# A change to a kernel

A Trainium2 kernel in raw Bass. Each change is traced through the code before it is run; then its result is given, and at the end why.

## The inputs

From the reference program:

~~~python
kernel_name = 'mk_metaformer_d1_conv_nchw1024_r2_adc235'
~~~

The reference program's inputs, by name, type and shape:

~~~text
x: float32 [4, 512, 24, 24]
L0_conv_global_token: float32 [1, 1, 128]
L0_conv_in_proj_w: float32 [512, 128]
L0_conv_conv_w: float32 [256, 4]
L0_conv_conv_b: float32 [256]
L0_conv_x_proj_w: float32 [40, 256]
L0_conv_dt_proj_w: float32 [256, 8]
L0_conv_dt_proj_b: float32 [256]
L0_conv_A_log: float32 [256, 16]
L0_conv_D: float32 [256]
L0_conv_out_proj_w: float32 [128, 256]
L0_ffn_memory_tokens: float32 [256, 128, 512]
L0_ffn_memory_router: float32 [512, 256]
~~~

## The kernel

This version passes the check below. Parts that the changes do not touch are left out, as marked.

~~~python
from contextlib import ExitStack
import concourse.bass as bass
from concourse import mybir
from concourse.bass import ds
F32 = mybir.dt.float32
BF16 = mybir.dt.bfloat16
U32 = mybir.dt.uint32
ACT = mybir.ActivationFunctionType
ALU = mybir.AluOpType
P = 128
BATCH, DIM, HH, WW = 4, 512, 24, 24
Q = DIM // P
HALVES = 2
NS = 16
RANK = 8
TAPS = 4
HIST = TAPS - 1
ROWS = 4
CHUNKS = HH // ROWS
TOK = ROWS * WW
T = TOK * Q
UNITS = CHUNKS * BATCH
SLOT = HIST + T
TOPK = 8
MEM, MT = 256, 128
BC = 2 * NS
PARTS = 3
DTROW = PARTS * BC
XROWS = DTROW + RANK
XP_M = XROWS
NEG_LIMIT = -44.0
EPS_C, EPS_T = 1e-6, 1e-5
LOG_C, LOG_D, LOG_G, LOG_H = 0.34222454, 1.83313539, 0.33814541, 1.75319741 ** 2
POOL_STATES = (3, 5, 7, 9, 11)
NPOOL = len(POOL_STATES)
NDVE = NS - NPOOL
HRING, MRING, CRING = 8, 4, 4
LAG = 3
GRP = 4
STAGES_PER_UNIT = NS + NPOOL
def dve_index(n):
    return sum(1 for m in range(n) if m not in POOL_STATES)
def pool_index(n):
    return POOL_STATES.index(n)
def staged(s):
    return [("B", s + 3)] * (s + 3 in POOL_STATES) + [("C", s + 2)]
def stage_index(kind, n):
    order = [("C", 0), ("C", 1)] + [use for s in range(NS - 2) for use in staged(s)]
    return order.index((kind, n))
def build(nc, x, tok, w_in, conv_w, conv_b, xp_w, dt_w, dt_b, a_log, dvec, op_w, mem, router, out):
    ctx = ExitStack()
    with ctx:
        def sb(name, shape, dt=F32):
            return ctx.enter_context(nc.sbuf_tensor(name, shape, dt))
        def sem(name):
            return ctx.enter_context(nc.semaphore(name))
        X = sb("X", [P, UNITS * T])
        XN = sb("XN", [P, (UNITS + BATCH) * SLOT])
        CAR = sb("CAR", [P, (UNITS + BATCH) * NS * HALVES])
        SCAN = sb("SCAN", [P, (HRING + MRING) * HALVES * T])
        HB = SCAN[:, 0:HRING * HALVES * T].rearrange("p (r h t) -> p r h t", r=HRING, h=HALVES)
        M = SCAN[:, HRING * HALVES * T:].rearrange("p (r h t) -> p r h t", r=MRING, h=HALVES)
        UDT = sb("UDT", [P, 6 * HALVES * T])
        UDTv = UDT[:, :].rearrange("p (k r h t) -> p k r h t", k=3, r=2, h=HALVES)
        U, DT, DTU = (UDTv[:, k] for k in range(3))
        CS = sb("CS", [P, CRING, T])
        BS = sb("BS", [P, 2, T])
        XC = sb("XC", [P, Q, TOK]); SQ = sb("SQ", [P, Q, TOK])
        LNV = sb("LNV", [P, TOK]); RSTD = sb("RSTD", [P, TOK])
        XC2 = sb("XC2", [P, Q, TOK]); SQ2 = sb("SQ2", [P, Q, TOK])
        LNV2 = sb("LNV2", [P, TOK]); RSTD2 = sb("RSTD2", [P, TOK])
        SG = sb("SG", [P, HALVES, T])
        SGZ = sb("SGZ", [P, HALVES, T])
        SE = sb("SE", [P, HALVES, T])
        SR = sb("SR", [P, HALVES, T])
        SS = sb("SS", [P, HALVES, T])
        GZ = sb("GZ", [P, HALVES, T])
        VV = sb("VV", [P, HALVES, T])
        PT = sb("PT", [DTROW, 2, T], BF16)
        PART = sb("PART", [DTROW, T], BF16)
        LESS = sb("LESS", [DTROW, PARTS - 1])
        XDT = sb("XDT", [P, T])
        WT = sb("WT", [P, HALVES, TAPS, P])
        WZT = sb("WZT", [P, HALVES, P])
        XPT = sb("XPT", [P, HALVES, XP_M])
        DTW = sb("DTW", [P, HALVES, P])
        OPT = sb("OPT", [P, HALVES, P])
        DD = sb("DD", [P, HALVES, P])
        IDENT = sb("IDENT", [P, P]); MEANW = sb("MEANW", [P, P])
        SEL = sb("SEL", [DTROW, BC, P], BF16)
        A = sb("A", [P, HALVES, NS]); AE = sb("AE", [P, HALVES, NS])
        CB_ = sb("conv_bias", [P, HALVES]); DV = sb("DV", [P, HALVES])
        CW = sb("CW", [P, HALVES, TAPS])
        EPSC = sb("EPSC", [P, 1]); EPST = sb("EPST", [P, 1])
        LOGB = sb("LOGB", [P, 2])
        RW = sb("RW", [P, Q, MEM])
        WNAT = SCAN[:, 0:512].rearrange("p (k c) -> p k c", k=4)
        WSC = SCAN[:, 512:1536].rearrange("p (k c) -> p k c", k=8)
        OPNAT = SCAN[:, 1536:1792]
        XPNAT = SCAN[0:RANK + BC, 1792:2048]
        DTNAT = SCAN[:, 2048:2048 + 2 * (XROWS + 1)].rearrange("p (k c) -> p k c", k=2)
        TKC = SCAN[:, 2304:2305]
        TU = SCAN[:, 2306:2308]; TSG = SCAN[:, 2308:2310]; TUC = SCAN[:, 2310:2312]
        TL = SCAN[:, 2312:2314]; TR = SCAN[:, 2576:2578]; TS = SCAN[:, 2578:2580]; TDT = SCAN[:, 2314:2316]; TDU = SCAN[:, 2316:2318]
        UB = SCAN[:, 2320:2576].rearrange("p (k c) -> p k c", k=2)
        GR = 16
        G = SCAN[:, 0:GR * DIM].rearrange("p (r d) -> p r d", r=GR)
        WI = UDT[:, 0:BATCH * TOPK * P].rearrange("p (k t) -> p k t", t=P)
# ... lines 109 to 111 left out
        SCO = SCAN[0:BATCH, GR * DIM + 64:GR * DIM + 64 + MEM]
        TOP = SCAN[0:BATCH, GR * DIM + 320:GR * DIM + 328]
        NMX = SCAN[0:BATCH, GR * DIM + 328:GR * DIM + 329]
        WEX = SCAN[0:BATCH, GR * DIM + 336:GR * DIM + 344]
        WSUM = SCAN[0:BATCH, GR * DIM + 344:GR * DIM + 345]
        WRC = SCAN[0:BATCH, GR * DIM + 345:GR * DIM + 346]
        WNM = SCAN[0:BATCH, GR * DIM + 352:GR * DIM + 360]
        WDG = SCAN[0:BATCH, GR * DIM + 360:GR * DIM + 392].rearrange("p (b k) -> p b k", b=BATCH)
        WBC = SCAN[:, GR * DIM + 400:GR * DIM + 432]
        IDX = sb("IDX", [BATCH, TOPK], U32)
        ONE4 = sb("ONE4", [BATCH, P])
        Yp = ctx.enter_context(nc.psum_tensor("Yp", [P, HALVES, 512], F32))
        DA = ctx.enter_context(nc.psum_tensor("DA", [P, HALVES, 512], F32))
        BB = ctx.enter_context(nc.psum_tensor("BB", [P, 512], F32))
        ST = ctx.enter_context(nc.psum_tensor("ST", [P, 512], F32))
        PP = ctx.enter_context(nc.psum_tensor("PP", [P, HALVES, 512], F32))
        STAT = PP[:, 1, 0:TOK]; STAT2 = PP[:, 0, 0:TOK]
        PPT = PP[:, :, 0:T]
        w_loaded = sem("w_loaded"); x0_loaded = sem("x0_loaded"); x_loaded = sem("x_loaded")
        ffn_loaded = sem("ffn_loaded")
        const_ready = sem("const_ready")
        zeroed = sem("zeroed")
# ... lines 134 to 138 left out
        conv_ready = sem("conv_ready"); clamped = sem("clamped"); sg_chain = sem("sg_chain")
# ... lines 140 to 142 left out
        relu_done = sem("relu_done"); sq_e_ready = sem("sq_e_ready"); cr_ready = sem("cr_ready"); r2_ready = sem("r2_ready"); m1_done = sem("m1_done"); dt_ready = sem("dt_ready"); dtu_ready = sem("dtu_ready")
# ... lines 144 to 156 left out
        N_WLOADS = 11
        block = ctx.enter_context(nc.Block())
        def unit_x(j):
            return X[:, ds(j * T, T)].rearrange("p (q t) -> p q t", q=Q)
        def unit_seq(j):
            return XN[:, ds(j * SLOT + HIST, T)]
        def by_row_parity(ap_qt, r1):
            return ap_qt[:, 2 * r1:2 * r1 + 2, :].rearrange("p r (h w) -> p h w r", w=WW)
        def seq_rows(ap_t, r1):
            return ap_t.rearrange("p (h r w s) -> p h r w s", h=ROWS, r=2, w=WW)[:, :, r1]
        def over_q(ap):
            return ap.unsqueeze(1).broadcast_to([P, Q, TOK])
        def over_halves(ap):
            return ap.unsqueeze(1).broadcast_to([P, HALVES, T])
        def positive(eng, s, v):
            if isinstance(v, int) and v <= 0:
                return
            assert isinstance(v, int) or v.min_val > 0
            eng.wait_ge(s, v)
        def run_units(eng, step, first_main=None):
            def unit(J, par, main=True, front=True, back=True, norm=True):
                prev = back
                for s in range(NS):
                    step(J, par, s, main, front, back, prev, norm)
            unit(-2, 0, main=False, front=False, back=False)
            unit(-1, 1, main=False, back=False)
            if first_main:
                first_main()
            unit(0, 0, back=False)
            unit(1, 1)
            with eng.Fori(1, (UNITS - 2) // 2) as i:
                unit(2 * i, 0)
                unit(2 * i + 1, 1)
            unit(UNITS - 2, 0, norm=False)
            unit(UNITS - 1, 1, front=False, norm=False)
            unit(UNITS, 0, main=False, front=False, norm=False)
        @block.sync
        def _(sp):
            xv = x.rearrange("b (p q) (c s) w -> c p b q (s w)", q=Q, s=ROWS)
            ov = out.rearrange("b (p q) (c s) w -> c b p q (s w)", q=Q, s=ROWS)
            Xc = X[:, :].rearrange("p (c b q t) -> p c b q t", c=CHUNKS, b=BATCH, q=Q)
            sp.dma_start(WNAT, w_in.rearrange("(k e) c -> e k c", e=P)).then_inc(w_loaded, 16)
            sp.dma_start(Xc[:, 0, 0], xv[0, :, 0]).then_inc(x0_loaded, 16)
            sp.dma_start(CW[:, :, :], conv_w.rearrange("(k e) t -> e k t", e=P)).then_inc(w_loaded, 16)
            sp.dma_start(OPNAT, op_w).then_inc(w_loaded, 16)
            sp.dma_start(XPNAT, xp_w).then_inc(w_loaded, 16)
            sp.dma_start(CB_[:, :], conv_b.rearrange("(k e) -> e k", e=P), allow_slow_non_contiguous=True).then_inc(w_loaded, 16)
            sp.dma_start(DV[:, :], dvec.rearrange("(k e) -> e k", e=P), allow_slow_non_contiguous=True).then_inc(w_loaded, 16)
            sp.dma_start(AE[:, :, :], a_log.rearrange("(k e) n -> e k n", e=P)).then_inc(w_loaded, 16)
            sp.dma_start(TKC, tok.rearrange("a b c -> c (a b)"), allow_slow_non_contiguous=True).then_inc(w_loaded, 16)
            sp.wait_ge(zeroed, 1)
            sp.dma_start(DTNAT[:, :, DTROW:XROWS],
                         dt_w.rearrange("(k e) r -> e k r", e=P)).then_inc(w_loaded, 16)
            sp.dma_start(DTNAT[:, :, XROWS:XROWS + 1],
                         dt_b.rearrange("(k e r) -> e k r", e=P, r=1), allow_slow_non_contiguous=True).then_inc(w_loaded, 16)
            sp.dma_start(RW[:, :, :], router.rearrange("(p q) m -> p q m", q=Q)).then_inc(w_loaded, 16)
            for b in range(1, BATCH):
                sp.dma_start(Xc[:, 0, b], xv[0, :, b]).then_inc(x_loaded, 16)
            for c in range(1, CHUNKS):
                for b in range(BATCH):
                    sp.dma_start(Xc[:, c, b], xv[c, :, b]).then_inc(x_loaded, 16)
            def store(c, b, j):
                sp.wait_ge(out_ready, j + 1)
                sp.dma_start(ov[ds(c, 1), ds(b, 1)].rearrange("c b p q t -> (c b p) q t"),
                             unit_seq(j).rearrange("p (q t) -> p q t", q=Q)).then_inc(stored, 16)
            with sp.Fori(2, CHUNKS) as c:
                with sp.Fori(0, BATCH) as b:
                    store(c, b, c * BATCH + b)
            sp.wait_ge(idx_ready, 1)
            sp.wait_ge(ysum_done, NS * UNITS)
            for b in range(BATCH):
                if b >= 2:
                    sp.wait_ge(g_used, b - 1)
                for k in range(TOPK):
                    m = sp.value_load(IDX[b:b + 1, k:k + 1], min_val=0, max_val=MEM - 1)
                    sp.dma_start(G[:, (b % 2) * TOPK + k, :],
                                 mem[ds(m, 1)].rearrange("a t d -> (a t) d")).then_inc(g_loaded[b], 16)
            sp.wait_ge(comb_done, BATCH)
            for c in range(2):
                for b in range(BATCH):
                    sp.dma_start(ov[c, b], unit_seq(c * BATCH + b).rearrange("p (q t) -> p q t", q=Q))\
                        .then_inc(stored, 16)
            sp.wait_ge(stored, 16 * UNITS)
        @block.gpsimd
        def _(pool):
# ... lines 242 to 251 left out
            for b in range(BATCH):
                pool.memset(XN[:, b * SLOT:b * SLOT + HIST - 1], 0.0).then_inc(const_ready, 1)
            pool.wait_ge(zeroed, 3)
            pool.affine_select(out=IDENT[:, :], in_=IDENT[:, :], compare_op=ALU.not_equal, fill=1.0,
                               base=0, pattern=[[-1, P]], channel_multiplier=1).then_inc(const_ready, 1)
            for part in range(PARTS):
                if part:
                    pool.wait_ge(zeroed, 3 + part)
                pool.affine_select(out=SEL[:, :, :], in_=SEL[:, :, :], compare_op=ALU.not_equal, fill=1.0,
                                   base=-part * BC, pattern=[[-1, BC], [0, P]],
                                   channel_multiplier=1).then_inc(zeroed if part < PARTS - 1 else const_ready, 1)
            pool.wait_ge(w_loaded, 16 * N_WLOADS)
            for b in range(BATCH):
                pool.tensor_copy(XN[:, b * SLOT + HIST - 1:b * SLOT + HIST], TKC).then_inc(const_ready, 1)
            def step(J, par, s, main, front, back, prev, norm):
                f, k, g, N = J + 1, J - 1, J + 2, NS * J + s
                fp = kp = 1 - par
                if main and (s > 0 or prev) or (s == 0 and prev):
                    n1 = (s - 1) % NS
                    unit1 = J if s else J - 1
                    pool.wait_ge(scan_done, 2 * N)
                    pool.wait_ge(st_copied, STAGES_PER_UNIT * unit1 + stage_index("C", n1) + 1)
                    positive(pool, ysum_done, N - MRING)
                    pool.tensor_tensor(M[:, n1 % MRING], HB[:, n1 % HRING],
                                       over_halves(CS[:, n1 % CRING]), ALU.mult).then_inc(m_ready, 1)
                if main and s + 2 in POOL_STATES:
                    n2 = s + 2
                    pool.wait_ge(st_copied, STAGES_PER_UNIT * J + stage_index("B", n2) + 1)
                    pool.wait_ge(dtu_ready, J + 1)
                    pool.wait_ge(car_saved, 4 * BATCH + 4 * J + (n2 - HRING) // GRP + 1)
                    pool.tensor_tensor(HB[:, n2 % HRING], DTU[:, par], over_halves(BS[:, pool_index(n2) % 2]),
                                       ALU.mult).then_inc(dbu_pool, 1)
                if front and s == 11:
                    pool.wait_ge(sq_e_ready, f + 1)
                    pool.tensor_tensor(SE[:, :, :], SE[:, :, :], SR[:, :, :], ALU.mult).then_inc(cr_ready, 1)
                if back and s == 13:
                    pool.wait_ge(rstd2_ready, k + 1)
                    pool.tensor_tensor(XC2[:, :, :], XC2[:, :, :], over_q(RSTD2[:, :]), ALU.mult)\
                        .then_inc(xh2_done, 1)
                if back and s == 14:
                    pool.wait_ge(xh2_done, k + 1)
                    pool.tensor_tensor(unit_seq(k).rearrange("p (q t) -> p q t", q=Q), XC2[:, :, :], unit_x(k),
                                       ALU.add).then_inc(out_ready, 1)
                if front and s == 13:
                    pool.wait_ge(dt_ready, f + 1)
                    pool.tensor_tensor(DTU[:, fp], DT[:, fp], U[:, fp], ALU.mult).then_inc(dtu_ready, 1)
                if norm and s == 15:
                    pool.wait_ge(rstd_ready, g + 1)
                    for r1 in range(2):
                        pool.tensor_tensor(seq_rows(unit_seq(g), r1), by_row_parity(XC[:, :, :], r1),
                                           by_row_parity(over_q(RSTD[:, :]), r1), ALU.mult).then_inc(xn_part, 1)
                    pool.wait_ge(xn_part, 2 * (g + 1))
                    pool.tensor_copy(XN[:, ds((g + BATCH) * SLOT, HIST)],
                                     XN[:, ds(g * SLOT + T, HIST)]).then_inc(xn_ready, 1)
            run_units(pool, step)
        @block.scalar
        def _(act):
# ... lines 309 to 348 left out
            def decay(J, par, n, N, h):
                positive(act, scan_done, 2 * N - 1 + h)
                act.activation(DA[:, h, 0:T], DT[:, par, h], ACT.Exp, scale=A[:, h, n:n + 1])\
                    .then_inc(da_ready, 1)
            def step(J, par, s, main, front, back, prev, norm):
                f, k, g, N = J + 1, J - 1, J + 2, NS * J + s
                fp = kp = 1 - par
                if main:
                    if s < NS - 1:
# ... lines 358 to 360 left out
                    if s < NS - 1 or front:
                        if n1 == 0:
                            act.wait_ge(dt_ready, unit + 1)
                        decay(unit, upar, n1, N + 1, 0)
                        act.wait_ge(st_ready, STAGES_PER_UNIT * unit + stage_index("C", n1) + 1)
                        positive(act, m_ready, N + 2 - CRING)
                        act.activation(CS[:, n1 % CRING], ST[:, 0:T], ACT.Copy).then_inc(st_copied, 1)
                        decay(unit, upar, n1, N + 1, 1)
                    for n in [n for kind, n in staged(s) if kind == "B"]:
                        act.wait_ge(st_ready, STAGES_PER_UNIT * J + stage_index("B", n) + 1)
                        positive(act, dbu_pool, NPOOL * J + pool_index(n) - 1)
                        act.activation(BS[:, pool_index(n) % 2], ST[:, 0:T], ACT.Copy).then_inc(st_copied, 1)
                if front and s == 3:
                    act.wait_ge(clamped, 2 * f + 2)
                    positive(act, u_ready, f)
                    act.activation(SG[:, :, :], U[:, fp], ACT.Exp, scale=-1.0).then_inc(sg_chain, 1)
                    act.wait_ge(sg_chain, 2 * f + 1)
                    act.activation(SG[:, :, :], SG[:, :, :], ACT.Ln, bias=1.0).then_inc(sg_chain, 1)
                if front and s == 4:
                    act.wait_ge(sg_chain, 2 * f + 2)
                    act.activation(SG[:, :, :], SG[:, :, :], ACT.Exp, scale=-1.0).then_inc(sg_ready, 1)
                if front and s == 5:
# ... lines 383 to 389 left out
                if front and s == 8:
                    act.wait_ge(dtp_ready, f + 1)
                    positive(act, dt_ready, f)
                    act.activation(SE[:, :, :], PPT, ACT.Abs).then_inc(sp_chain, 1)
                    act.activation(DT[:, fp], PPT, ACT.Relu).then_inc(relu_done, 1)
                if front and s == 9:
                    act.wait_ge(sp_chain, 3 * f + 1)
# ... lines 397 to 403 left out
                if back and s == 11:
                    act.wait_ge(xc2_ready, k + 1)
                    act.activation(SQ2[:, :, :], XC2[:, :, :], ACT.Square).then_inc(sq2_ready, 1)
                if front and s == 11:
                    act.wait_ge(cr_ready, f + 1)
                    act.activation(SR[:, :, :], SE[:, :, :], ACT.Square, scale=1.0 / LOG_C).then_inc(r2_ready, 1)
                if front and s == 12:
                    act.wait_ge(r2_ready, 2 * f + 1)
                    act.activation(SS[:, :, :], SR[:, :, :], ACT.Square, bias=LOGB[:, 1:2]).then_inc(r2_ready, 1)
                if back and s == 12:
                    act.wait_ge(var2_ready, k + 1)
                    act.activation(LNV2[:, :], STAT2, ACT.Ln, bias=EPST[:, 0:1]).then_inc(ln2_done, 1)
                    act.wait_ge(ln2_done, k + 1)
                    positive(act, out_ready, k)
                    act.activation(RSTD2[:, :], LNV2[:, :], ACT.Exp, scale=-0.5).then_inc(rstd2_ready, 1)
                if norm and s == 13:
                    act.wait_ge(xc_ready, g + 1)
                    positive(act, var_ready, g)
                    act.activation(SQ[:, :, :], XC[:, :, :], ACT.Square).then_inc(sq_ready, 1)
                if main and s == 13:
                    act.wait_ge(z_clamped, J + 1)
                    positive(act, gz_ready, J)
                    act.activation(SGZ[:, :, :], GZ[:, :, :], ACT.Exp, scale=-1.0).then_inc(sgz_chain, 1)
                if norm and s == 14:
                    act.wait_ge(var_ready, g + 1)
                    act.activation(LNV[:, :], STAT, ACT.Ln, bias=EPSC[:, 0:1]).then_inc(ln_done, 1)
                    act.wait_ge(ln_done, g + 1)
                    positive(act, xn_ready, g)
                    act.activation(RSTD[:, :], LNV[:, :], ACT.Exp, scale=-0.5).then_inc(rstd_ready, 1)
# ... lines 433 to 438 left out
            def first_main():
                act.wait_ge(dt_ready, 1)
                decay(0, 0, 0, 0, 0)
                act.wait_ge(st_ready, 1)
                act.activation(CS[:, 0], ST[:, 0:T], ACT.Copy).then_inc(st_copied, 1)
                decay(0, 0, 0, 0, 1)
# ... lines 445 to 454 left out
        def _(pe):
# ... lines 456 to 482 left out
            last.then_inc(set_pe, 1)
            def spread_b(unit, par, n):
                before = NDVE * unit + dve_index(n)
                positive(pe, dbu_dve, before)
                pe.matmul(BB[:, 0:T], SEL[:, n], PT[:, par], start=True, stop=True).then_inc(b_ready, 1)
            def spread_b_pool(unit, par, n):
                pe.wait_ge(st_copied, STAGES_PER_UNIT * unit + stage_index("B", n))
                pe.matmul(ST[:, 0:T], SEL[:, n], PT[:, par], start=True, stop=True).then_inc(st_ready, 1)
            def spread_c(unit, par, n):
                positive(pe, st_copied, STAGES_PER_UNIT * unit + stage_index("C", n))
                pe.matmul(ST[:, 0:T], SEL[:, NS + n], PT[:, par], start=True, stop=True).then_inc(st_ready, 1)
            def step(J, par, s, main, front, back, prev, norm):
                f, k, g, N = J + 1, J - 1, J + 2, NS * J + s
                fp = kp = 1 - par
                if main:
                    if s + 2 < NS and s + 2 not in POOL_STATES:
                        spread_b(J, par, s + 2)
                    elif s + 2 >= NS and front:
                        spread_b(J + 1, 1 - par, s + 2 - NS)
                if main and s + 3 in POOL_STATES:
                    spread_b_pool(J, par, s + 3)
                if main and s >= LAG or prev and s < LAG:
                    n3 = (s - LAG) % NS
                    pe.wait_ge(m_ready, N - LAG + 1)
# ... lines 507 to 512 left out
                if main and s == 7:
                    for h in range(HALVES):
                        pe.matmul(Yp[:, h, 0:T], DD[:, h], U[:, par, h], start=False, stop=False)
                if front and s < 3:
                    if s == 0:
                        pe.wait_ge(xn_ready, f + 1)
                        positive(pe, relu_done, f)
                        positive(pe, z_clamped, J)
                        positive(pe, ln2_done, k)
                    for m in range(s * 3, min(s * 3 + 3, HALVES * TAPS)):
                        h, tap = m // TAPS, m % TAPS
                        if m == TAPS:
                            pe.wait_ge(ln_done, g)
                        last = pe.matmul(PP[:, h, 0:T], WT[:, h, tap], XN[:, ds(f * SLOT + tap, T)],
                                         start=tap == 0, stop=tap == TAPS - 1)
                        if tap == TAPS - 1:
                            last.then_inc(conv_ready, 1)
                if front and s == 5:
                    pe.wait_ge(u_ready, f + 1)
                    for h in range(HALVES):
                        last = pe.matmul(PP[0:XROWS, 1, 0:T], XPT[:, h], U[:, fp, h], start=h == 0, stop=h == 1)
                    last.then_inc(xp_ready, 1)
                if back and s == 5:
                    pe.wait_ge(v_ready, k + 1)
                    if front:
                        pe.wait_ge(clamped, 2 * f + 1)
# ... lines 539 to 551 left out
                if back and s == 9:
                    pe.wait_ge(x2_ready, k + 1)
                    if front:
                        pe.wait_ge(relu_done, f + 1)
                    for q in range(Q):
                        last = pe.matmul(STAT2, MEANW[:, :], unit_x(k)[:, q], start=q == 0, stop=q == Q - 1)
                    last.then_inc(mean2_ready, 1)
                if main and s == 10:
                    if back:
                        pe.wait_ge(xc2_ready, k + 1)
                    elif front:
                        pe.wait_ge(relu_done, f + 1)
                    for h in range(HALVES):
                        last = pe.matmul(PP[:, h, 0:T], WZT[:, h], unit_seq(J), start=True, stop=True)
                    last.then_inc(z_ready, 1)
                if norm and s == 12:
                    if isinstance(g, int) and g == 0:
                        pe.wait_ge(x0_loaded, 16)
                    else:
                        pe.wait_ge(x_loaded, 16 * (UNITS - 1))
                    if main:
                        pe.wait_ge(z_clamped, J + 1)
                    elif front:
                        pe.wait_ge(relu_done, f + 1)
                    for q in range(Q):
                        last = pe.matmul(STAT, MEANW[:, :], unit_x(g)[:, q], start=q == 0, stop=q == Q - 1)
                    last.then_inc(mean_ready, 1)
                if back and s == 12:
                    if main:
                        pe.wait_ge(z_clamped, J + 1)
                    pe.wait_ge(sq2_ready, k + 1)
                    for q in range(Q):
                        last = pe.matmul(STAT2, MEANW[:, :], SQ2[:, q], start=q == 0, stop=q == Q - 1)
                    last.then_inc(var2_ready, 1)
                if norm and s == 14:
                    pe.wait_ge(sq_ready, g + 1)
                    for q in range(Q):
                        last = pe.matmul(STAT, MEANW[:, :], SQ[:, q], start=q == 0, stop=q == Q - 1)
                    last.then_inc(var_ready, 1)
                if main and s < NS - 2:
                    spread_c(J, par, s + 2)
                elif main and front:
                    spread_c(J + 1, 1 - par, s + 2 - NS)
            def first_main():
                pe.wait_ge(parts_ready, 1)
                spread_b(0, 0, 0)
                spread_c(0, 0, 0)
                spread_c(0, 0, 1)
                spread_b(0, 0, 1)
            run_units(pe, step, first_main)
            X0v = X[:, 0:BATCH * T].rearrange("p (b q t) -> p q b t", b=BATCH, q=Q)[:, :, :, 0]
            pe.wait_ge(out_ready, UNITS)
            for q in range(Q):
                last = pe.matmul(PP[:, 0, 0:4], MEANW[:, :], X0v[:, q], start=q == 0, stop=q == Q - 1)
# ... lines 606 to 627 left out
        def _(dve):
# ... lines 629 to 669 left out
            dve.tensor_copy(CAR[:, NS * HALVES:BATCH * NS * HALVES].rearrange("p (b n) -> p b n", b=BATCH - 1),
                            CAR[:, 0:NS * HALVES].unsqueeze(1).broadcast_to([P, BATCH - 1, NS * HALVES]))\
                .then_inc(car_saved, 4 * BATCH)
            def drive(unit, par, n, N):
                positive(dve, m_ready, N - HRING + 1)
                dve.wait_ge(b_ready, NDVE * unit + dve_index(n) + 1)
                dve.tensor_tensor(HB[:, n % HRING], DTU[:, par], over_halves(BB[:, 0:T]), ALU.mult)\
                    .then_inc(dbu_dve, 1)
            def step(J, par, s, main, front, back, prev, norm):
                f, k, g, N = J + 1, J - 1, J + 2, NS * J + s
                fp = kp = 1 - par
                if back and s == 1:
                    dve.wait_ge(sgz_ready, k + 1)
# ... lines 683 to 686 left out
                    positive(dve, op_ready, k)
                    dve.tensor_tensor(VV[:, :, :], Yp[:, :, 0:T], GZ[:, :, :], ALU.mult).then_inc(v_ready, 1)
                if s % GRP == 1 and (main and s > 1 or prev and s == 1):
                    g = (s // GRP - 1) % GRP
                    unit = J if s > 1 else J - 1
                    dve.wait_ge(scan_done, 2 * (N - 1))
                    dve.tensor_copy(CAR[:, ds((unit + BATCH) * NS * HALVES + g * GRP * HALVES, GRP * HALVES)]
                                    .rearrange("p (n h) -> p n h", h=HALVES),
                                    HB[:, (g % 2) * GRP:(g % 2) * GRP + GRP, :, T - 1]).then_inc(car_saved, 1)
                if main:
                    if s + 1 < NS and s + 1 not in POOL_STATES:
                        drive(J, par, s + 1, N + 1)
# ... lines 699 to 703 left out
                    else:
                        dve.wait_ge(dbu_dve, NDVE * J + dve_index(s) + 1)
                    dve.wait_ge(car_saved, 4 * J + s // GRP + 1)
                    for h in range(HALVES):
                        dve.wait_ge(da_ready, 2 * N + h + 1)
                        dve.tensor_tensor_scan(HB[:, s % HRING, h], DA[:, h, 0:T], HB[:, s % HRING, h],
                                               CAR[:, ds(J * NS * HALVES + s * HALVES + h, 1)],
                                               ALU.mult, ALU.add).then_inc(scan_done, 1)
                if front and s == 2:
                    for h in range(HALVES):
                        dve.wait_ge(conv_ready, 2 * f + h + 1)
                        dve.tensor_scalar(U[:, fp, h], PP[:, h, 0:T], CB_[:, h:h + 1], NEG_LIMIT, ALU.add, ALU.max)\
                            .then_inc(clamped, 1)
                if front and s == 4:
                    dve.wait_ge(clamped, 2 * f + 2)
                    dve.wait_ge(sg_ready, f + 1)
                    dve.tensor_tensor(U[:, fp], U[:, fp], SG[:, :, :], ALU.mult).then_inc(u_ready, 1)
                if front and s == 6:
                    dve.wait_ge(hi_ready, f + 1)
                    dve.scalar_tensor_tensor(out=PP[0:DTROW, 1, 0:T], in0=PART[:, :], scalar=LESS[:, 0:1],
                                             in1=PP[0:DTROW, 1, 0:T], op0=ALU.mult, op1=ALU.add)\
                        .then_inc(res_ready, 1)
                if back and s == 6:
                    dve.wait_ge(op_ready, k + 1)
                    for r1 in range(2):
                        xr = by_row_parity(unit_x(k), r1)
                        last = dve.tensor_tensor(xr, xr, seq_rows(PP[:, 0, 0:T], r1), ALU.add)
                    last.then_inc(x2_ready, 1)
                if front and s == 7:
                    dve.wait_ge(mid_ready, f + 1)
                    dve.scalar_tensor_tensor(out=PT[:, fp], in0=PART[:, :], scalar=LESS[:, 1:2],
                                             in1=PP[0:DTROW, 1, 0:T], op0=ALU.mult, op1=ALU.add)\
# ... lines 736 to 740 left out
                if main and s == 11:
                    dve.wait_ge(z_ready, J + 1)
                    if back:
                        dve.wait_ge(v_ready, k + 1)
                    dve.tensor_scalar(GZ[:, :, :], PPT, NEG_LIMIT, None, ALU.max).then_inc(z_clamped, 1)
                if front and s == 12:
                    dve.wait_ge(r2_ready, 2 * f + 1)
                    dve.scalar_tensor_tensor(out=SE[:, :, :], in0=SR[:, :, :], scalar=LOG_D, in1=SE[:, :, :],
                                             op0=ALU.add, op1=ALU.mult).then_inc(m1_done, 1)
                if norm and s == 12:
                    dve.wait_ge(mean_ready, g + 1)
                    positive(dve, xn_ready, g)
                    dve.tensor_tensor(XC[:, :, :], unit_x(g), over_q(STAT), ALU.subtract).then_inc(xc_ready, 1)
                if front and s == 13:
                    dve.wait_ge(r2_ready, 2 * f + 2)
                    dve.wait_ge(m1_done, 2 * f + 1)
                    dve.scalar_tensor_tensor(out=SE[:, :, :], in0=SS[:, :, :], scalar=LOG_H, in1=SE[:, :, :],
                                             op0=ALU.add, op1=ALU.mult).then_inc(m1_done, 1)
                    dve.wait_ge(relu_done, f + 1)
                    dve.wait_ge(m1_done, 2 * f + 2)
                    dve.tensor_tensor(DT[:, fp], DT[:, fp], SE[:, :, :], ALU.add).then_inc(dt_ready, 1)
            def first_main():
                dve.wait_ge(dtu_ready, 1)
                drive(0, 0, 0, 0)
# ... lines 765 to 799 left out
_NAMES = ["x", "L0_conv_global_token", "L0_conv_in_proj_w", "L0_conv_conv_w", "L0_conv_conv_b",
          "L0_conv_x_proj_w", "L0_conv_dt_proj_w", "L0_conv_dt_proj_b", "L0_conv_A_log", "L0_conv_D",
          "L0_conv_out_proj_w", "L0_ffn_memory_tokens", "L0_ffn_memory_router"]
def kernel(**inputs):
# ... lines 804 to 808 left out
    for name in _NAMES:
        a = np.ascontiguousarray(inputs[name])
        arrays[f"in_{name}"] = a
        args.append(nc.dram_tensor(f"in_{name}", a.shape, mybir.dt.from_np(a.dtype), kind="ExternalInput").ap())
    shape = inputs["x"].shape
    result = nc.dram_tensor("out_0", shape, F32, kind="ExternalOutput").ap()
# ... lines 815 to 818 left out
~~~

## The check

Each version is built for the chip and then run in the instruction-level simulator with its race detector on. The run must end, and the outputs must be finite and agree with the reference within bounds. A version can fail by a data race, a semaphore race, a deadlock, NaN or inf, wrong values, a read of memory that it has not written, or a refusal by the build. The simulator fills memory that was never written with NaN and refuses most reads of bytes that still belong to an earlier tile. The race detector takes semaphore waits and drains, with what follows from them, as order. Queue order serves between TensorE's matmuls and transposes, except in the row-tile case below; on another engine it does not order a compute instruction's write after an earlier compute instruction's read, whatever the distance. It also counts as data races, when nothing orders them, two engines on one PSUM bank and 32-partition quadrant, reads included; two matmuls from different row tiles of one tiling mode into one bank and quadrant; and two Pool instructions in which different Q7 cores both read or both write the same 16 partitions, the cores being counted from each operand's start partition. A wait on an engine's compute instruction covers its earlier compute instructions. Most reads of SBUF or PSUM bytes last written under another tensor's name are refused, padding included.

## Change 1, to the kernel above

~~~diff
--- before.py
+++ after.py
@@ -127,7 +127,8 @@
         PP = ctx.enter_context(nc.psum_tensor("PP", [P, HALVES, 512], F32))
         STAT = PP[:, 1, 0:TOK]; STAT2 = PP[:, 0, 0:TOK]
         PPT = PP[:, :, 0:T]
-        w_loaded = sem("w_loaded"); x0_loaded = sem("x0_loaded"); x_loaded = sem("x_loaded")
+        w_loaded = sem("w_loaded"); x_loaded = sem("x_loaded")
+        x_first = [sem(f"x_first{b}") for b in range(BATCH)]
         ffn_loaded = sem("ffn_loaded")
         const_ready = sem("const_ready")
         zeroed = sem("zeroed")
@@ -174,29 +175,32 @@
             assert isinstance(v, int) or v.min_val > 0
             eng.wait_ge(s, v)
         def run_units(eng, step, first_main=None):
-            def unit(J, par, main=True, front=True, back=True, norm=True):
+            def unit(J, par, main=True, front=True, back=True, conv=True, norm=True):
                 prev = back
                 for s in range(NS):
-                    step(J, par, s, main, front, back, prev, norm)
+                    step(J, par, s, main, front, back, prev, conv, norm)
+            unit(-3, 1, main=False, front=False, back=False, conv=False)
             unit(-2, 0, main=False, front=False, back=False)
             unit(-1, 1, main=False, back=False)
             if first_main:
                 first_main()
             unit(0, 0, back=False)
             unit(1, 1)
-            with eng.Fori(1, (UNITS - 2) // 2) as i:
+            with eng.Fori(1, (UNITS - 4) // 2) as i:
                 unit(2 * i, 0)
                 unit(2 * i + 1, 1)
-            unit(UNITS - 2, 0, norm=False)
-            unit(UNITS - 1, 1, front=False, norm=False)
-            unit(UNITS, 0, main=False, front=False, norm=False)
+            unit(UNITS - 4, 0)
+            unit(UNITS - 3, 1, norm=False)
+            unit(UNITS - 2, 0, conv=False, norm=False)
+            unit(UNITS - 1, 1, front=False, conv=False, norm=False)
+            unit(UNITS, 0, main=False, front=False, conv=False, norm=False)
         @block.sync
         def _(sp):
             xv = x.rearrange("b (p q) (c s) w -> c p b q (s w)", q=Q, s=ROWS)
             ov = out.rearrange("b (p q) (c s) w -> c b p q (s w)", q=Q, s=ROWS)
             Xc = X[:, :].rearrange("p (c b q t) -> p c b q t", c=CHUNKS, b=BATCH, q=Q)
             sp.dma_start(WNAT, w_in.rearrange("(k e) c -> e k c", e=P)).then_inc(w_loaded, 16)
-            sp.dma_start(Xc[:, 0, 0], xv[0, :, 0]).then_inc(x0_loaded, 16)
+            sp.dma_start(Xc[:, 0, 0], xv[0, :, 0]).then_inc(x_first[0], 16)
             sp.dma_start(CW[:, :, :], conv_w.rearrange("(k e) t -> e k t", e=P)).then_inc(w_loaded, 16)
             sp.dma_start(OPNAT, op_w).then_inc(w_loaded, 16)
             sp.dma_start(XPNAT, xp_w).then_inc(w_loaded, 16)
@@ -211,7 +215,7 @@
                          dt_b.rearrange("(k e r) -> e k r", e=P, r=1), allow_slow_non_contiguous=True).then_inc(w_loaded, 16)
             sp.dma_start(RW[:, :, :], router.rearrange("(p q) m -> p q m", q=Q)).then_inc(w_loaded, 16)
             for b in range(1, BATCH):
-                sp.dma_start(Xc[:, 0, b], xv[0, :, b]).then_inc(x_loaded, 16)
+                sp.dma_start(Xc[:, 0, b], xv[0, :, b]).then_inc(x_first[b], 16)
             for c in range(1, CHUNKS):
                 for b in range(BATCH):
                     sp.dma_start(Xc[:, c, b], xv[c, :, b]).then_inc(x_loaded, 16)
@@ -263,8 +267,8 @@
             pool.wait_ge(w_loaded, 16 * N_WLOADS)
             for b in range(BATCH):
                 pool.tensor_copy(XN[:, b * SLOT + HIST - 1:b * SLOT + HIST], TKC).then_inc(const_ready, 1)
-            def step(J, par, s, main, front, back, prev, norm):
-                f, k, g, N = J + 1, J - 1, J + 2, NS * J + s
+            def step(J, par, s, main, front, back, prev, conv, norm):
+                f, k, g, N = J + 1, J - 1, J + 3, NS * J + s
                 fp = kp = 1 - par
                 if main and (s > 0 or prev) or (s == 0 and prev):
                     n1 = (s - 1) % NS
@@ -350,8 +354,8 @@
                 positive(act, scan_done, 2 * N - 1 + h)
                 act.activation(DA[:, h, 0:T], DT[:, par, h], ACT.Exp, scale=A[:, h, n:n + 1])\
                     .then_inc(da_ready, 1)
-            def step(J, par, s, main, front, back, prev, norm):
-                f, k, g, N = J + 1, J - 1, J + 2, NS * J + s
+            def step(J, par, s, main, front, back, prev, conv, norm):
+                f, k, g, N = J + 1, J - 1, J + 3, NS * J + s
                 fp = kp = 1 - par
                 if main:
                     if s < NS - 1:
@@ -370,13 +374,13 @@
                         act.wait_ge(st_ready, STAGES_PER_UNIT * J + stage_index("B", n) + 1)
                         positive(act, dbu_pool, NPOOL * J + pool_index(n) - 1)
                         act.activation(BS[:, pool_index(n) % 2], ST[:, 0:T], ACT.Copy).then_inc(st_copied, 1)
-                if front and s == 3:
+                if front and s == 1:
                     act.wait_ge(clamped, 2 * f + 2)
                     positive(act, u_ready, f)
                     act.activation(SG[:, :, :], U[:, fp], ACT.Exp, scale=-1.0).then_inc(sg_chain, 1)
+                if front and s == 2:
                     act.wait_ge(sg_chain, 2 * f + 1)
                     act.activation(SG[:, :, :], SG[:, :, :], ACT.Ln, bias=1.0).then_inc(sg_chain, 1)
-                if front and s == 4:
                     act.wait_ge(sg_chain, 2 * f + 2)
                     act.activation(SG[:, :, :], SG[:, :, :], ACT.Exp, scale=-1.0).then_inc(sg_ready, 1)
                 if front and s == 5:
@@ -404,10 +408,9 @@
                 if back and s == 11:
                     act.wait_ge(xc2_ready, k + 1)
                     act.activation(SQ2[:, :, :], XC2[:, :, :], ACT.Square).then_inc(sq2_ready, 1)
-                if front and s == 11:
+                if front and s == 12:
                     act.wait_ge(cr_ready, f + 1)
                     act.activation(SR[:, :, :], SE[:, :, :], ACT.Square, scale=1.0 / LOG_C).then_inc(r2_ready, 1)
-                if front and s == 12:
                     act.wait_ge(r2_ready, 2 * f + 1)
                     act.activation(SS[:, :, :], SR[:, :, :], ACT.Square, bias=LOGB[:, 1:2]).then_inc(r2_ready, 1)
                 if back and s == 12:
@@ -416,7 +419,7 @@
                     act.wait_ge(ln2_done, k + 1)
                     positive(act, out_ready, k)
                     act.activation(RSTD2[:, :], LNV2[:, :], ACT.Exp, scale=-0.5).then_inc(rstd2_ready, 1)
-                if norm and s == 13:
+                if norm and s == 11:
                     act.wait_ge(xc_ready, g + 1)
                     positive(act, var_ready, g)
                     act.activation(SQ[:, :, :], XC[:, :, :], ACT.Square).then_inc(sq_ready, 1)
@@ -424,7 +427,7 @@
                     act.wait_ge(z_clamped, J + 1)
                     positive(act, gz_ready, J)
                     act.activation(SGZ[:, :, :], GZ[:, :, :], ACT.Exp, scale=-1.0).then_inc(sgz_chain, 1)
-                if norm and s == 14:
+                if norm and s == 12:
                     act.wait_ge(var_ready, g + 1)
                     act.activation(LNV[:, :], STAT, ACT.Ln, bias=EPSC[:, 0:1]).then_inc(ln_done, 1)
                     act.wait_ge(ln_done, g + 1)
@@ -491,16 +494,14 @@
             def spread_c(unit, par, n):
                 positive(pe, st_copied, STAGES_PER_UNIT * unit + stage_index("C", n))
                 pe.matmul(ST[:, 0:T], SEL[:, NS + n], PT[:, par], start=True, stop=True).then_inc(st_ready, 1)
-            def step(J, par, s, main, front, back, prev, norm):
-                f, k, g, N = J + 1, J - 1, J + 2, NS * J + s
+            def step(J, par, s, main, front, back, prev, conv, norm):
+                f, k, g, N = J + 1, J - 1, J + 3, NS * J + s
                 fp = kp = 1 - par
                 if main:
                     if s + 2 < NS and s + 2 not in POOL_STATES:
                         spread_b(J, par, s + 2)
                     elif s + 2 >= NS and front:
                         spread_b(J + 1, 1 - par, s + 2 - NS)
-                if main and s + 3 in POOL_STATES:
-                    spread_b_pool(J, par, s + 3)
                 if main and s >= LAG or prev and s < LAG:
                     n3 = (s - LAG) % NS
                     pe.wait_ge(m_ready, N - LAG + 1)
@@ -513,26 +514,12 @@
                 if main and s == 7:
                     for h in range(HALVES):
                         pe.matmul(Yp[:, h, 0:T], DD[:, h], U[:, par, h], start=False, stop=False)
-                if front and s < 3:
-                    if s == 0:
-                        pe.wait_ge(xn_ready, f + 1)
-                        positive(pe, relu_done, f)
-                        positive(pe, z_clamped, J)
-                        positive(pe, ln2_done, k)
-                    for m in range(s * 3, min(s * 3 + 3, HALVES * TAPS)):
-                        h, tap = m // TAPS, m % TAPS
-                        if m == TAPS:
-                            pe.wait_ge(ln_done, g)
-                        last = pe.matmul(PP[:, h, 0:T], WT[:, h, tap], XN[:, ds(f * SLOT + tap, T)],
-                                         start=tap == 0, stop=tap == TAPS - 1)
-                        if tap == TAPS - 1:
-                            last.then_inc(conv_ready, 1)
-                if front and s == 5:
+                if front and s == 4:
                     pe.wait_ge(u_ready, f + 1)
                     for h in range(HALVES):
                         last = pe.matmul(PP[0:XROWS, 1, 0:T], XPT[:, h], U[:, fp, h], start=h == 0, stop=h == 1)
                     last.then_inc(xp_ready, 1)
-                if back and s == 5:
+                if back and s == 4:
                     pe.wait_ge(v_ready, k + 1)
                     if front:
                         pe.wait_ge(clamped, 2 * f + 1)
@@ -561,18 +548,19 @@
                         pe.wait_ge(xc2_ready, k + 1)
                     elif front:
                         pe.wait_ge(relu_done, f + 1)
+                    if norm:
+                        pe.wait_ge(xc_ready, g + 1)
                     for h in range(HALVES):
                         last = pe.matmul(PP[:, h, 0:T], WZT[:, h], unit_seq(J), start=True, stop=True)
                     last.then_inc(z_ready, 1)
-                if norm and s == 12:
-                    if isinstance(g, int) and g == 0:
-                        pe.wait_ge(x0_loaded, 16)
+                if norm and s == 9:
+                    if isinstance(g, int) and g < BATCH:
+                        pe.wait_ge(x_first[g], 16)
                     else:
-                        pe.wait_ge(x_loaded, 16 * (UNITS - 1))
-                    if main:
-                        pe.wait_ge(z_clamped, J + 1)
-                    elif front:
+                        pe.wait_ge(x_loaded, 16 * (UNITS - BATCH))
+                    if front:
                         pe.wait_ge(relu_done, f + 1)
+                    positive(pe, ln_done, g)
                     for q in range(Q):
                         last = pe.matmul(STAT, MEANW[:, :], unit_x(g)[:, q], start=q == 0, stop=q == Q - 1)
                     last.then_inc(mean_ready, 1)
@@ -583,11 +571,35 @@
                     for q in range(Q):
                         last = pe.matmul(STAT2, MEANW[:, :], SQ2[:, q], start=q == 0, stop=q == Q - 1)
                     last.then_inc(var2_ready, 1)
-                if norm and s == 14:
+                if norm and s == 12:
+                    if main:
+                        pe.wait_ge(z_clamped, J + 1)
                     pe.wait_ge(sq_ready, g + 1)
                     for q in range(Q):
                         last = pe.matmul(STAT, MEANW[:, :], SQ[:, q], start=q == 0, stop=q == Q - 1)
                     last.then_inc(var_ready, 1)
+                if conv and s >= 13:
+                    if s == 13:
+                        pe.wait_ge(xn_ready, J + 3)
+                        if back:
+                            pe.wait_ge(ln2_done, k + 1)
+                        elif main:
+                            pe.wait_ge(z_clamped, J + 1)
+                        elif front:
+                            pe.wait_ge(relu_done, f + 1)
+                    for m in range((s - 13) * 3, min((s - 13) * 3 + 3, HALVES * TAPS)):
+                        h, tap = m // TAPS, m % TAPS
+                        if m == TAPS:
+                            if norm:
+                                pe.wait_ge(ln_done, g + 1)
+                            else:
+                                pe.wait_ge(z_clamped, J + 1)
+                        last = pe.matmul(PP[:, h, 0:T], WT[:, h, tap], XN[:, ds((J + 2) * SLOT + tap, T)],
+                                         start=tap == 0, stop=tap == TAPS - 1)
+                        if tap == TAPS - 1:
+                            last.then_inc(conv_ready, 1)
+                if main and s + 3 in POOL_STATES:
+                    spread_b_pool(J, par, s + 3)
                 if main and s < NS - 2:
                     spread_c(J, par, s + 2)
                 elif main and front:
@@ -675,8 +687,8 @@
                 dve.wait_ge(b_ready, NDVE * unit + dve_index(n) + 1)
                 dve.tensor_tensor(HB[:, n % HRING], DTU[:, par], over_halves(BB[:, 0:T]), ALU.mult)\
                     .then_inc(dbu_dve, 1)
-            def step(J, par, s, main, front, back, prev, norm):
-                f, k, g, N = J + 1, J - 1, J + 2, NS * J + s
+            def step(J, par, s, main, front, back, prev, conv, norm):
+                f, k, g, N = J + 1, J - 1, J + 3, NS * J + s
                 fp = kp = 1 - par
                 if back and s == 1:
                     dve.wait_ge(sgz_ready, k + 1)
@@ -709,27 +721,27 @@
                         dve.tensor_tensor_scan(HB[:, s % HRING, h], DA[:, h, 0:T], HB[:, s % HRING, h],
                                                CAR[:, ds(J * NS * HALVES + s * HALVES + h, 1)],
                                                ALU.mult, ALU.add).then_inc(scan_done, 1)
-                if front and s == 2:
+                if front and s == 0:
                     for h in range(HALVES):
                         dve.wait_ge(conv_ready, 2 * f + h + 1)
                         dve.tensor_scalar(U[:, fp, h], PP[:, h, 0:T], CB_[:, h:h + 1], NEG_LIMIT, ALU.add, ALU.max)\
                             .then_inc(clamped, 1)
-                if front and s == 4:
+                if front and s == 3:
                     dve.wait_ge(clamped, 2 * f + 2)
                     dve.wait_ge(sg_ready, f + 1)
                     dve.tensor_tensor(U[:, fp], U[:, fp], SG[:, :, :], ALU.mult).then_inc(u_ready, 1)
-                if front and s == 6:
+                if front and s == 5:
                     dve.wait_ge(hi_ready, f + 1)
                     dve.scalar_tensor_tensor(out=PP[0:DTROW, 1, 0:T], in0=PART[:, :], scalar=LESS[:, 0:1],
                                              in1=PP[0:DTROW, 1, 0:T], op0=ALU.mult, op1=ALU.add)\
                         .then_inc(res_ready, 1)
-                if back and s == 6:
+                if back and s == 5:
                     dve.wait_ge(op_ready, k + 1)
                     for r1 in range(2):
                         xr = by_row_parity(unit_x(k), r1)
                         last = dve.tensor_tensor(xr, xr, seq_rows(PP[:, 0, 0:T], r1), ALU.add)
                     last.then_inc(x2_ready, 1)
-                if front and s == 7:
+                if front and s == 6:
                     dve.wait_ge(mid_ready, f + 1)
                     dve.scalar_tensor_tensor(out=PT[:, fp], in0=PART[:, :], scalar=LESS[:, 1:2],
                                              in1=PP[0:DTROW, 1, 0:T], op0=ALU.mult, op1=ALU.add)\
@@ -747,7 +759,7 @@
                     dve.wait_ge(r2_ready, 2 * f + 1)
                     dve.scalar_tensor_tensor(out=SE[:, :, :], in0=SR[:, :, :], scalar=LOG_D, in1=SE[:, :, :],
                                              op0=ALU.add, op1=ALU.mult).then_inc(m1_done, 1)
-                if norm and s == 12:
+                if norm and s == 9:
                     dve.wait_ge(mean_ready, g + 1)
                     positive(dve, xn_ready, g)
                     dve.tensor_tensor(XC[:, :, :], unit_x(g), over_q(STAT), ALU.subtract).then_inc(xc_ready, 1)
~~~

### Trace

1. Diff inventory, in order.
   - Semaphores: `x0_loaded` goes and `x_first[0..3]` arrives. `x_loaded` now covers units 4 to 23.
   - `run_units`: new flag `conv`, new unit -3, loop shortened, tail extended.
   - Sync: the first four X loads increment `x_first[b]`.
   - Pool, ScalarE, PE, VectorE `step`: `g` becomes J+3.
   - ScalarE: SG chain moves to s=1 and 2, SR/SS to s=12, SQ to s=11, LNV/RSTD to s=12.
   - PE: xp and out-projection move from s=5 to s=4. Conv moves from the front block at s<3 to s>=13 of the unit before, on PP banks 0 and 1. Mean moves to s=9 and var to s=12 (bank 1). `spread_b_pool` moves late in the step, and z gains a wait on `xc_ready`.
   - VectorE: clamp to s=0, U product to s=3, residual to s=5, x2 to s=5, PT to s=6, XC subtraction from s=12 to s=9.

2. Do the units cover everything once? UNITS=24. The Fori runs i=1..9, so J=2..19, followed by 20, 21, 22, 23 and 24. Norm runs for J=-3..20, giving g=0..23. Conv runs for J=-2..21, giving units 0..23. Front runs for J=-1..22, giving f=0..23. Parities alternate. The coverage is complete.

3. Loads. J=-3..0 are Python ints with g=0..3, each waiting `x_first[g]` for 16, with one DMA per semaphore. J=1 has g=4 and waits `x_loaded` for 16*20=320, and exactly 20 DMAs increment it. The printed lines show no stale use of `x0_loaded`.

4. Conv on PP bank 0. For J=0 it waits `xn_ready` 3 and `z_clamped` 1; with back it waits `ln2_done` k+1, which follows `var2` and the z clamp. For J=-1 it waits `relu_done` 1. For J=-2 no earlier loop step used bank 0. Bank 1 starts at m=4 (s=14) with `ln_done` g+1, the last STAT read, or `z_clamped` J+1 when norm is off (J=21). The removed waits on `relu_done` and `z_clamped` are therefore replaced.

5. U overwrite at s=0. Clamp writes `U[:, fp]`, last read by PE in the DD matmul at s=7 of the preceding unit. VectorE waits `conv_ready` 2f+1, whose matmul PE issues at s=14 of that unit, after the DD matmul; a wait on a PE matmul covers the earlier matmuls. SG at s=1 waits `clamped` 2f+2 and `u_ready` f. Ordered.

6. Mean on PE at s=9: `relu_done` f+1 clears ScalarE's PPT reads, and `ln_done` g clears the previous LNV read. Then z at s=10 waits `xc_ready` g+1 so that STAT has been consumed. That protection relies on VectorE's s=9 subtraction really being tied to the g of this unit, which needs testing in VectorE's own `step`.

7. VectorE `step` at s=9. At its head, `f, k, g, N = J + 1, J - 1, J + 3, NS * J + s`. Further down stands the unchanged block:
   `if s % GRP == 1 and (main and s > 1 or prev and s == 1):` / `g = (s // GRP - 1) % GRP`.
   It rebinds `g` as a local. Is g still J+3 when `if norm and s == 9:` is reached? 9 % 4 = 1, so with main on the block runs and g = (2 - 1) % 4 = 1. No printed line restores it. In the passing version the subtraction stood at s=12, where 12 % 4 = 0, so the rebinding never reached it.

8. First trips. J=-3, -2, -1 have main off. At s=9 the block is skipped, so g = 0, 1, 2 and three correct XC results follow. At J=0, main and norm are on, g should be 3 but is 1:
   - `dve.wait_ge(mean_ready, g + 1)` becomes a wait for 2, already reached in J=-2.
   - `positive(dve, xn_ready, g)` becomes a wait for 1, already past.
   - The subtraction reads `unit_x(1)` and STAT, writes XC, and takes `xc_ready` to 4.
   Middle trip J=10: the same constants 2 and 1 and `unit_x(1)`, instead of g=13. Last norm trip J=20: g should be 23, is 1.

9. Does another wait order the J=0 STAT read after PE's mean for unit 3? Before it in step 9, VectorE drives n=10, with `b_ready` from PE's step-8 `spread_b`, and scans n=9. If n=9 is a Pool state its input comes through Pool, from PE's `spread_b_pool(9)` in step 6. `da_ready` for n=9 comes from ScalarE step 8, whose latest printed PE dependencies there are step-7 and step-8 ST spreads. The mean matmuls sit in PE step 9, after all of those. Lines 699 to 703 and 736 to 740 are left out (partly left out: kernel, step). The next block, on `z_ready` at s=11, is too late. PE's mean itself waits only on loads, `relu_done`, `ln_done` and the usual `m_ready`, none of which is VectorE's subtraction. So the VectorE read of bank 1 and the PE write of bank 1, on the same quadrants, stand unordered in both directions. The Trainium skill's PSUM page makes two engines on one bank and quadrant at once a collision.

10. XC in the same trip: the write should wait for `xn_ready` 3, Pool's two reads of XC for unit 2 at J=-1, s=15. With the wait at 1, could J=0's other waits cover it? PE's conv at s=13 of J=0 needs `xn_ready` 3, but that is later than step 9. Pool's later M products are ordered behind its s=15 work: `m_ready` for J=0 follows Pool's unit -1 on that queue and reaches VectorE through other waits. The XC overwrite may thus be covered; the STAT pair does not benefit.

11. Can it hang before that? Step 9 at J=0 increments `xc_ready` anyway, so z passes. The late `spread_b_pool` keeps the B-then-C order of `staged`. At s=4 PE waits `u_ready` (VectorE s=3, fed by ScalarE s=2), so ScalarE's step-4 wait for B(7) is met. The mid stage and the dt matmul (partly left out: kernel, step) cannot be judged from printed lines.

12. Values: if the run went on, units 3 to 23 would be centred from unit 1's X with a foreign mean, finite but wrong in the output. That shows only when outputs are compared. The unordered STAT access arises at J=0, and the detector is on during the run. Forecast: a data race on PP bank 1 between VectorE's XC subtraction and PE's mean matmul, with wrong values behind it.

Verdict before the run: it fails with a data race (chance of passing: 2 in 100).

### Result

The version failed with a data race.

~~~text
PsumBankConflict: PSUM bank conflict (core 0): Activation READ(PP) and the earlier DVE READ(PP) both use PSUM bank 7, partitions 0-31, and nothing orders them: the earlier instruction is DVE instruction #71 and engine Activation is only synchronized with DVE instructions through #66.
Prior Instruction I-5624 : DVE TensorTensor wait:S[xn_ready]>=1 out=[dt.float32@XC_set:[[384, 128], [1, 384]]] in=[dt.float32@X_set+384:[[9216, 128], [1, 384]], dt.float32@PP_set+512:[[1024, 128], [0, 4], [1, 96]]] op=AluOpType.subtract  update:S[xc_ready]++1
Current Instruction I-1937 : ACT Activation wait:S[dt_ready]>=1 out=[dt.float32@SE_set:[[768, 128], [1, 768]]] in=[dt.float32@PP_set:[[1024, 128], [512, 2], [1, 384]], 0, 1, 0] func=ActivationFunctionType.Abs  update:S[sp_chain]++1
~~~

## Trying a fix

Steps 7 and 8 found it: `xn_ready]>=1` and `X_set+384` are the rebound `g = 1` at J=0; `PP_set+512` is bank 7. ScalarE's `Abs`, `dt_ready]>=1`, is f=1. Renaming the carry block's local restores `mean_ready` 4, behind `relu_done` 2; waits alone would leave unit 1.

~~~diff
--- before.py
+++ after.py
@@ -700,10 +700,10 @@
                     dve.tensor_tensor(VV[:, :, :], Yp[:, :, 0:T], GZ[:, :, :], ALU.mult).then_inc(v_ready, 1)
                 if s % GRP == 1 and (main and s > 1 or prev and s == 1):
-                    g = (s // GRP - 1) % GRP
+                    grp = (s // GRP - 1) % GRP
                     unit = J if s > 1 else J - 1
                     dve.wait_ge(scan_done, 2 * (N - 1))
-                    dve.tensor_copy(CAR[:, ds((unit + BATCH) * NS * HALVES + g * GRP * HALVES, GRP * HALVES)]
+                    dve.tensor_copy(CAR[:, ds((unit + BATCH) * NS * HALVES + grp * GRP * HALVES, GRP * HALVES)]
                                     .rearrange("p (n h) -> p n h", h=HALVES),
-                                    HB[:, (g % 2) * GRP:(g % 2) * GRP + GRP, :, T - 1]).then_inc(car_saved, 1)
+                                    HB[:, (grp % 2) * GRP:(grp % 2) * GRP + GRP, :, T - 1]).then_inc(car_saved, 1)
                 if main:
                     if s + 1 < NS and s + 1 not in POOL_STATES:
~~~

At J=0 the subtraction now waits `mean_ready` 4 and `xn_ready` 3. PE's mean waits `relu_done` 2, so `Abs` and `Relu` precede the VectorE read, and z waits for `xc_ready` 4. The carry copies keep their addresses, and no count changes. No cycle appears among the printed waits. The remaining risk is a hidden fault around the left-out mid-stage and dt matmul lines, whose neighbours moved by one step; it looks small. Chance of passing: 88 in 100.

The patched version passed the check.

The run confirms that restoring `g` as J+3 removes the reported conflict and that the outputs then agree; the patched version was not run on a chip. The patch cures the fault: the subtraction takes its own unit and waits again, while the carry copies keep their addresses. No moved block is undone and no order is added beyond the intended waits. The printed lines show no second rebinding of `g` to mend.

## Why change 1 failed

The deciding rule is the check's: two engines on one PSUM bank and quadrant, reads included, must be ordered. In the passing kernel the subtraction stood at s=12, where the `% GRP == 1` block does not run, and `g` is local to each step call. A chip would be harmed too: the Trainium skill's PSUM page measures ScalarE-read against VectorE-read as a collision with wrong data.

The trace in hindsight. The forecast of a data race was right. Step 7 decided it and step 8 holds. Step 12 names the pair wrongly: "between VectorE's XC subtraction and PE's mean matmul". The reported pair is VectorE's subtraction and ScalarE's Abs, both at J=0. The subtraction of J=-2 has the same operands and the same `xn_ready` wait, but `Abs` waits `dt_ready` 1, which VectorE raises at J=-1, so that one is ordered. Step 6 had noted that `relu_done` clears ScalarE's PPT reads, but step 9 did not carry that over to the lost wait. The PE pair of step 9 was not reported; the patched version waits `mean_ready` 4 and reads `unit_x(3)` at J=0, so neither it nor the wrong unit of step 12 remains. Steps 9 and 11 touch left-out lines and say so. Step 10's doubt closes by code: VectorE's s=9 `drive` waits `m_ready` 3, which Pool reaches after its s=15 reads.

To carry over. When a block moves to another step of a schedule, check whether each short name it uses, here `g`, is reassigned earlier in the same function under a condition true at the new step. Then list every engine's access that the intended wait covered transitively, such as ScalarE's reads behind `relu_done`.
